# A change to a kernel

A Trainium2 kernel in raw Bass for eight cores. Each change is traced through the code before it is run; then its result is given, and at the end why.

## The kernel

This version passes the check below. Parts that the changes do not touch are left out, as marked.

~~~python
from contextlib import ExitStack
import concourse.bass as bass
from concourse import mybir
ALU = mybir.AluOpType
ACT = mybir.ActivationFunctionType
AX = mybir.AxisListType
F32 = mybir.dt.float32
F32R = mybir.dt.float32r
I32 = mybir.dt.int32
CORES = 8
P = 128
R = 512 // CORES
H = 1024
KT = H // P
KH = KT // 2
NF = 8
NPAIR = 6
NG = NF // 2
NE = NF + 2
D1, D2, DC = 512, 256, 16
BANK = 512
SQ = 32
HALVES = ((0, KH), (KH, KH))
QUARTERS = ((0, KH), (KT, KH), (KH, KH), (KT + KH, KH))
def by_rows(layer, parts):
# ... lines 26 to 41 stand in the diff
SEL_N1, SEL_N2, SEL_A1, SEL_O1, SEL_Z, SEL_T1, SEL_T2 = range(7)
N_SEL = 7
EXTRA_ROWS = 16
LO_AT = 32
EK = LO_AT + EXTRA_ROWS
X_BIAS, X_WD = 0, H
X_W = X_WD + D1
# ... lines 49 to 65 stand in the diff
        def place(name, shape, dt, at=None):
            size = 4
            for n in shape[1:]:
                size *= n
            if at is None:
                at = used[0]
                used[0] += (size + 31) // 32 * 32
            return nc.alloc_sbuf_tensor_at(name, shape, dt, offset=at)
# ... lines 74 to 78 left out
        w_raw = place("w_raw", [P, RAW_RING, UNIT], F32, at_ring)
        w_lo = place("w_lo", [P, RAW_RING, UNIT], F32R, at_ring)
        w_hi = place("w_hi", [P, HI_RING, UNIT], F32R)
# ... lines 82 to 86 left out
        e_rows = [place(f"e_rows{g}", [P, H], F32, at_rows[g]) for g in range(NG)]
        rest = e_rows[0]
        or1 = place("or1", [P, 2, KT, 2, R], F32R)
        entries = place("entries", [P, KT, NE, R], F32)
        rows_a = place("rows_a", [P, H], F32)
        rows_b = place("rows_b", [P, H], F32, at_rows[2])
        t_rows = place("t_rows", [P, H], F32)
        at_st = area(3 * KT * 2 * R * 4)
        and2 = place("and2", [P, KT, 2, R], F32R, at_st)
# ... lines 96 to 102 stand in the diff
        con = place("con", [P, C_COLS], F32)
        w3_sb = place("w3_sb", [R, D2], F32)
        y_terms = place("y_terms", [R, D2], F32)
        y = place("y", [R, SQ], F32)
# ... lines 107 to 138 stand in the diff
        tps = [ctx.enter_context(nc.psum_tensor(f"tps{i}", [P, KT, P], F32)) for i in range(2)]
        def halved(h):
            return slice(h * KH, (h + 1) * KH)
        sums = [[t[:, h * KH:h * KH + KH // 2, :].rearrange("p k (j b) -> p (k j) b", j=2) for h in range(2)] for t in tps]
        ident = con[:, C_IDENT:C_IDENT + P]
        half_sum = con[:, C_SUM:C_SUM + R]
        field_no = con[:, C_FIELD_NO:C_FIELD_NO + NF]
        pair_fields = ints_f[:, I_FIELD + 2:I_FIELD + NF]
        n0, n1 = ints_f[:, I_FIELD:I_FIELD + 1], ints_f[:, I_FIELD + 1:I_FIELD + 2]
        def sem(name):
            return ctx.enter_context(nc.semaphore(name))
        ints_in, consts_in, w3_in = sem("ints_in"), sem("consts_in"), sem("w3_in")
        extras_zero, extras_in = sem("extras_zero"), sem("extras_in")
        raw_in = [sem(f"raw_in{i}") for i in range(RAW_RING)]
        hi_set, lo_set, unit_used = sem("hi_set"), sem("lo_set"), sem("unit_used")
        extras_hi, extras_lo = sem("extras_hi"), sem("extras_lo")
# ... lines 155 to 170 stand in the diff
        block = ctx.enter_context(nc.Block())
        @block.sync
        def _(sp):
            sp.dma_start(ints_i[:], ints).then_inc(ints_in, 16)
# ... lines 175 to 187 stand in the diff
            sp.wait_ge(stored_second, 16)
        @block.gpsimd
        def _(pool):
# ... lines 191 to 197 stand in the diff
            def bank(a, b):
                return acc[a][:, b * BANK:(b + 1) * BANK]
            def part_of(x, part, k0):
                return lambda i: x[:, part, k0 + i, :]
# ... lines 202 to 218 stand in the diff
                for k in range(h * KH, (h + 1) * KH):
                    ins = pe.transpose(tp[:, k, :], rows[:, k * P:(k + 1) * P], ident)
                ins.then_inc(done, 1)
            def summed_transposes(dst, rows, done):
                for k in range(KH):
                    ins = pe.matmul(dst[:, k, :], rows[:, k * P:(k + 1) * P], half_sum, start=True, stop=True)
                ins.then_inc(done, 1)
            def busy(n):
                for _ in range(n):
# ... lines 228 to 242 stand in the diff
                              start=h == 0 and k == 0, stop=False)
                lo_pass(u, bank(0, b), part_of(x, HI, h * KH))
                if h == 1:
# ... lines 246 to 254 stand in the diff
            for i in range(4):
                u, h, b = U_N2 + i, i // 2, i % 2
                pe.wait_ge(hid_hi, h + 1)
                hi_pass(u, bank(1, b), part_of(hid, HI, h * KH))
                lo_pass(u, bank(1, b), part_of(hid, HI, h * KH))
                if i == 0:
# ... lines 261 to 270 stand in the diff
                u, q, b = U_A1 + i, i // 2, i % 2
                xs, k0 = and1[q % 2], q // 2 * KH
                pe.wait_ge(slot_hi, 2 * q + 2)
# ... lines 274 to 279 stand in the diff
                hi_pass(u, bank(0, b), part_of(xs, LO, k0), q == 3).then_inc(unit_used, 1)
            for b in range(2):
                bias(bank(1, b), BANK, b, SEL_O1)
            for i in range(8):
                u, q, b = U_O1 + i, i // 2, i % 2
                pe.wait_ge(slot_hi, 9 + q % 2)
                pe.wait_ge(slot_lo, 9 + q % 2)
                xs = both_of(or1[:, q % 2], q // 2 * KH)
                hi_pass(u, bank(1, b), xs)
                lo_pass(u, bank(1, b), xs, q == 3).then_inc(unit_used, 1)
# ... lines 290 to 294 left out
            for i in range(4):
# ... lines 296 to 298 left out
                xs = both_of(and2, h * KH)
                hi_pass(u, bank(0, b), xs)
                lo_pass(u, bank(0, b), xs).then_inc(unit_used, 1)
                if i in (1, 2):
# ... lines 303 to 354 stand in the diff
                act.activation(rows[:, cols], acc[a][:, cols], func).then_inc(ready, 1)
            def entry_hi(dst, entry, tiles, ready):
                act.copy(dst, entries[:, tiles, bass.ds(entry, 1), :]).then_inc(ready, 1)
# ... lines 358 to 386 stand in the diff
            weights_hi(6)
            act.wait_ge(hid_tp, 1)
            act.copy(hid[:, HI, halved(0), :], tps[0][:, halved(0), :]).then_inc(hid_hi, 1)
            read_out(rows_a, 0, 1, ACT.Relu, U_N1 + 4, n1_rows)
            weights_hi(7)
# ... lines 392 to 399 stand in the diff
            act.wait_ge(t_set[0], 1)
            for j in range(2):
                entry_hi(halves_of(and1[0])[:, halved(0), j:j + 1, :], slot[2 * j], halved(0), slot_hi)
            read_out(t_rows, 1, 1, ACT.Tanh, U_N2 + 4, n2_rows)
            for j in range(2):
                entry_hi(halves_of(and1[1])[:, halved(0), j:j + 1, :], slot[2 * j + 1], halved(0), slot_hi)
# ... lines 406 to 419 left out
            for h in range(2):
                act.wait_ge(and_tp, h + 1)
                act.copy(and2[:, halved(h), HI, :], sums[0][h]).then_inc(and_hi, 1)
                weights_hi(20 + h)
            for u in range(22, U_A2 + 2):
                weights_hi(u)
            for b in range(2):
                if b == 0:
# ... lines 428 to 452 stand in the diff
        def _(dve):
            links = [0]
            def link(ins):
                links[0] += 1
# ... lines 457 to 465 stand in the diff
            def halves_of(x, part):
# ... lines 467 to 541 stand in the diff
            dve.wait_ge(hid_hi, 1)
            dve.tensor_tensor(hid[:, LO, halved(0), :], tps[0][:, halved(0), :], hid[:, HI, halved(0), :].bitcast(F32),
                              ALU.subtract).then_inc(hid_lo, 1)
            weights_lo(7)
# ... lines 546 to 554 stand in the diff
                    entry_lo(halves_of(and1[g], LO)[:, halved(h), j:j + 1, :], halves_of(and1[g], HI)[:, halved(h), j:j + 1, :],
                             slot[2 * j + g], halved(h), slot_lo)
            and_lo_part(0, 0)
            and_lo_part(1, 0)
            dve.wait_ge(t_tp, 2)
            dve.tensor_copy(entries[:, halved(1), NF:NE, :].rearrange("p k j b -> p k (j b)"), tps[1][:, halved(1), :]).then_inc(t_set[1], 1)
# ... lines 561 to 572 left out
            for h in range(2):
                dve.wait_ge(and_hi, h + 1)
                dve.tensor_tensor(and2[:, halved(h), LO, :], sums[0][h], and2[:, halved(h), HI, :].bitcast(F32),
                                  ALU.subtract).then_inc(and_lo, 1)
                weights_lo(20 + h)
            weights_lo(22)
            add_rest(NG)
            for u in range(23, U_A2 + 4):
                weights_lo(u)
            for h in range(2):
                dve.wait_ge(or_hi, h + 1)
# ... lines 584 to 616 stand in the diff
            dve.transpose(y_row[:], y[:]).then_inc(y_set, 1)
def kernel(**inputs):
    import numpy as np
    import concourse.bacc as bacc
    from concourse.bass_utils import run_bass_kernel_spmd
    a = {n: np.asarray(v) for n, v in inputs.items()}
    tables = [a[f"tbl_{f}"] for f in range(NF)]
# ... lines 624 to 633 stand in the diff
    for kind, row, n in ((SEL_O1, B_O1, 1), (SEL_Z, B_A2, 2), (SEL_Z, B_O2, 1), (SEL_T1, B_T1, 1), (SEL_T2, B_T2, 1)):
        times[row, kind, 0] = n
    biases = np.zeros((EXTRA_ROWS, H), np.float32)
    for row, b in ((B_N1, rec["bn1"]), (B_N2, rec["bn2"]), (B_A1, rec["ba1"]), (B_O1, rec["bo1"]), (B_A2, rec["ba2"]),
# ... lines 638 to 648 stand in the diff
        rows = slice(c * R, (c + 1) * R)
# ... lines 650 to 661 stand in the diff
    results = run_bass_kernel_spmd(nc, in_maps, core_ids=list(range(CORES))).results
    return np.concatenate([r["out"] for r in results], axis=0)
~~~

## The check

Each version is built for the chip and then run in the instruction-level simulator with its race detector on. The run must end, and the outputs must be finite and agree with the reference within bounds. A version can fail by a data race, a semaphore race, a deadlock, NaN or inf, wrong values, a read of memory that it has not written, or a refusal by the build. The simulator fills memory that was never written with NaN and refuses most reads of bytes that still belong to an earlier tile.

## Change 1, to the kernel above

~~~diff
--- before.py
+++ after.py
@@ -26,16 +26,23 @@
     return [(layer, k, n, c, BANK) for k, n in parts for c in (0, BANK)]
 UNITS = (by_rows("n1", HALVES) + by_rows("n2", HALVES) + by_rows("a1", QUARTERS) + by_rows("o1", QUARTERS)
          + by_rows("a2", HALVES)
-         + [("o2", 0, KH, 0, BANK), ("o2", KH, KH, 0, BANK), ("o2", 0, KH, BANK, BANK), ("o2", 4, 2, BANK, BANK),
-            ("o2", 6, 2, BANK, BANK)]
-         + [("t1", 0, KH, 0, D1), ("t1", 4, 2, 0, D1), ("t1", 6, 1, 0, D1), ("t1", 7, 1, 0, D1)]
-         + [("t2", 0, D1 // P, 0, D2)])
+         + [("o2", 0, KH, 0, BANK), ("o2", 4, 2, 0, BANK), ("o2", 6, 2, 0, BANK)]
+         + [("o2", k, n, BANK, BANK) for k, n in ((0, 2), (2, 2), (4, 2), (6, 1), (7, 1))]
+         + [("t1", k, n, 0, D1) for k, n in ((0, 2), (2, 2), (4, 2), (6, 1), (7, 1))])
 N_UNIT = len(UNITS)
-FIRST = {name: [v[0] for v in UNITS].index(name) for name in ("n1", "n2", "a1", "o1", "a2", "o2", "t1", "t2")}
-U_N1, U_N2, U_A1, U_O1, U_A2, U_O2, U_T1, U_T2 = FIRST.values()
+FIRST = {name: [v[0] for v in UNITS].index(name) for name in ("n1", "n2", "a1", "o1", "a2", "o2", "t1")}
+U_N1, U_N2, U_A1, U_O1, U_A2, U_O2, U_T1 = FIRST.values()
+U_Z1 = U_O2 + 3
+DIRECT = (U_Z1 + 3, U_Z1 + 4, U_T1 + 4)
+SPLIT = [u for u in range(N_UNIT) if u not in DIRECT]
+IN_TURN = list(range(U_Z1 + 2)) + [U_Z1 + 3, U_Z1 + 4, U_Z1 + 2, U_T1, U_T1 + 1, U_T1 + 4, U_T1 + 2, U_T1 + 3]
+USED = {u: n + 1 for n, u in enumerate(IN_TURN)}
 UNIT = KH * BANK
 RAW_RING = 9
 HI_RING = 4
+T2_AT = 20
+def split_no(u):
+    return SPLIT.index(u)
 def unit_columns(u):
     return UNITS[u][2] * UNITS[u][4]
 B_N1, B_N2, B_A1, B_O1, B_A2, B_O2, B_T1, B_T2 = range(8)
@@ -49,17 +56,17 @@
 X_DENSE = X_W
 X_TIMES = X_DENSE + R
 X_COLS = X_TIMES + 2 * N_SEL
-I_IDS = 0
-I_OFFS = I_IDS + NG
-I_FIELD = I_OFFS + NG
+I_IDS, I_FIELD = 0, NF
 I_MINE = I_FIELD + NF
 I_COLS = I_MINE + 1
 C_IDENT, C_SUM = 0, P
 C_FIELD_NO = C_SUM + R
-C_SECOND = C_FIELD_NO + NF
+C_OFFS = C_FIELD_NO + NF
+C_PLACE = C_OFFS + NF
+C_SECOND = C_PLACE + NG
 C_COLS = C_SECOND + 1
 WARM_UP, BUSY_SHORT, BUSY_LONG = 36, 4, 6
-def program(nc, table, ints, consts, extras, w3, stream, out):
+def program(nc, table, ints, consts, extras, w3, stream, wt2, out):
     V = table.shape[0]
     with ExitStack() as ctx:
         used = [(nc.sbuf_base + 63) // 64 * 64]
@@ -96,7 +103,10 @@
         or2 = place("or2", [P, KT, 2, R], F32R, at_st + KT * 2 * R * 4)
         z = place("z", [P, KT, 2, R], F32R, at_st + 2 * KT * 2 * R * 4)
         extras_raw = place("extras_raw", [EK, X_COLS], F32, at_st)
-        h1 = place("h1", [P, D1 // P * 2 + 1, R], F32R)
+        or2_last = place("or2_last", [P, 2, R], F32)
+        z_last = place("z_last", [P, R], F32)
+        h1 = place("h1", [P, D1 // P, R], F32)
+        t2 = place("t2", [P, D1 // P, D2], F32)
         ex = place("ex", [EK, X_W], F32R)
         sel = place("sel", [EK, N_SEL, P], F32R)
         dense = place("dense", [EK, 2, R], F32R)
@@ -107,32 +117,43 @@
         y_row = place("y_row", [R, SQ], F32)
         ints_i = place("ints_i", [P, I_COLS], I32)
         ints_f = place("ints_f", [P, I_COLS], F32)
+        row_no = place("row_no", [P, NF], F32)
+        same = place("same", [P, 1], F32)
+        wrap = place("wrap", [P, 1], F32)
+        step = place("step", [P, 1], F32)
+        second = place("second", [P, 1], F32)
+        mine = place("mine", [P, 1], F32)
+        mine_pick = place("mine_pick", [P, NF], F32)
+        mine_row = place("mine_row", [P, 1], F32)
+        mine_idx = place("mine_idx", [P, 1], I32)
+        is_second = place("is_second", [P, NF], F32)
+        field_le0 = place("field_le0", [P, NF], F32)
+        field_le1 = place("field_le1", [P, NF], F32)
+        is_n0 = place("is_n0", [P, NF], F32)
+        is_n1 = place("is_n1", [P, NF], F32)
+        first_two = place("first_two", [P, NF], F32)
+        in_not = place("in_not", [P, NF], F32)
+        order = place("order", [P, NF], F32)
+        placed = place("placed", [P, NF], F32)
+        entry_of = place("entry_of", [P, NF], F32)
+        gathered = place("gathered", [P, NG, NF], F32)
+        picked = place("picked", [P, NG, NF], F32)
+        e_row = place("e_row", [P, NG], F32)
         e_idx = place("e_idx", [P, NG], I32)
-        slot_n0 = place("slot_n0", [P, NPAIR], F32)
-        slot_n1 = place("slot_n1", [P, NPAIR], F32)
-        slot_in = place("slot_in", [P, NPAIR], F32)
-        slot_up = place("slot_up", [P, NPAIR], F32)
-        slot_add = place("slot_add", [P, NPAIR], F32)
+        slot_is = place("slot_is", [P, NPAIR, NF], F32)
+        slot_pick = place("slot_pick", [P, NPAIR, NF], F32)
         slot_no = place("slot_no", [P, NPAIR], F32)
         slot_entry = place("slot_entry", [P, NPAIR], I32)
-        slot_is = place("slot_is", [P, NPAIR, NF], F32)
-        is_n0 = place("is_n0", [P, NF], F32)
-        is_n1 = place("is_n1", [P, NF], F32)
-        in_not = place("in_not", [P, NF], F32)
         paired = place("paired", [P, NF], F32)
-        unpaired = place("unpaired", [P, NF], F32)
         n_paired = place("n_paired", [P, 1], F32)
         count = place("count", [P, 1], F32)
         inv_count = place("inv_count", [P, 1], F32)
         used_up = place("used_up", [P, NF], F32)
         alone = place("alone", [P, NF], F32)
+        alone_pick = place("alone_pick", [P, NG, NF], F32)
         w_rest = place("w_rest", [P, NG], F32)
-        is_mine = place("is_mine", [P, NF], F32)
+        t_alone = place("t_alone", [P, NF], F32)
         t_pick = place("t_pick", [P, NF], F32)
-        t_sum = place("t_sum", [P, 1], F32)
-        same = place("same", [P, 1], F32)
-        again = place("again", [P, 1], F32)
-        t_once = place("t_once", [P, 1], F32)
         w_t = place("w_t", [P, 1], F32)
         nc.sbuf_tensor("fence", [P, used[0] - nc.sbuf_base], mybir.dt.uint8).__enter__()
         acc = [ctx.enter_context(nc.psum_tensor(f"acc{i}", [P, H], F32)) for i in range(2)]
@@ -155,16 +176,18 @@
         prep, idx_set, entry_set = sem("prep"), sem("idx_set"), sem("entry_set")
         rows_in = [sem(f"rows_in{g}") for g in range(NG)]
         rest_added = sem("rest_added")
+        t2_in = sem("t2_in")
+        x_tp, x_hi, x_lo, x_kept = sem("x_tp"), sem("x_hi"), sem("x_lo"), sem("x_kept")
         emb_tp, emb_set = sem("emb_tp"), [sem("emb_set0"), sem("emb_set1")]
-        x_hi, x_lo = sem("x_hi"), sem("x_lo")
         n1_rows, hid_tp, hid_hi, hid_lo = sem("n1_rows"), sem("hid_tp"), sem("hid_hi"), sem("hid_lo")
         n2_rows, t_tp, t_set = sem("n2_rows"), sem("t_tp"), [sem("t_set0"), sem("t_set1")]
         slot_hi, slot_lo = sem("slot_hi"), sem("slot_lo")
         a1_rows, and_tp, and_hi, and_lo = sem("a1_rows"), sem("and_tp"), sem("and_hi"), sem("and_lo")
         o1_rows, or_tp, or_hi, or_lo = sem("o1_rows"), sem("or_tp"), sem("or_hi"), sem("or_lo")
+        or_last, z_end = sem("or_last"), sem("z_end")
         z_rows, z_tp, z_hi, z_lo = sem("z_rows"), sem("z_tp"), sem("z_hi"), sem("z_lo")
         t1_rows = sem("t1_rows")
-        h1_tp, h1_hi, h1_lo, h1_pad = sem("h1_tp"), sem("h1_hi"), sem("h1_lo"), sem("h1_pad")
+        h1_tp, h1_set, t2_done = sem("h1_tp"), sem("h1_set"), sem("t2_done")
         y_zero, y_summed, y_set = sem("y_zero"), sem("y_summed"), sem("y_set")
         stored, stored_second = sem("stored"), sem("stored_second")
         HI, LO = 0, 1
@@ -175,13 +198,18 @@
             at = 0
             for u in range(N_UNIT):
                 n = unit_columns(u)
-                if u in (1, 2):
-                    sp.wait_ge(rows_in[u], 16)
                 if u >= RAW_RING:
-                    sp.wait_ge(unit_used, u - RAW_RING + 1)
+                    sp.wait_ge(unit_used, USED[u - RAW_RING])
                 sp.dma_start(w_raw[:, u % RAW_RING, 0:n],
                              stream[at:at + P * n].rearrange("(p c) -> p c", p=P)).then_inc(raw_in[u % RAW_RING], 16)
                 at += P * n
+                if u == 0:
+                    sp.wait_ge(extras_zero, 1)
+                    for row in (0, LO_AT):
+                        sp.dma_start(extras_raw[row:row + EXTRA_ROWS, :], extras).then_inc(extras_in, 16)
+                if u == T2_AT:
+                    sp.dma_start(t2[:], wt2.rearrange("(k p) n -> p k n", p=P)).then_inc(t2_in, 16)
+                    sp.dma_start(w3_sb[:], w3).then_inc(w3_in, 16)
             sp.wait_ge(y_set, 1)
             sp.dma_start(out[0:SQ, :].rearrange("b o -> o b"), y_row[0:1, :]).then_inc(stored, 16)
             sp.wait_ge(stored, 16)
@@ -191,7 +219,12 @@
             pool.memset(extras_raw[0:LO_AT, :], 0.0).then_inc(extras_zero, 1)
             pool.wait_ge(idx_set, 1)
             for g in range(NG):
-                pool.indirect_dma_start(e_rows[g][:], None, table, bass.IndirectOffsetOnAxis(ap=e_idx[:, g:g + 1], axis=0),
+                if g == 1:
+                    pool.wait_ge(idx_set, 2)
+                if g > 0:
+                    pool.wait_ge(raw_in[g], 16)
+                idx = e_idx[:, g:g + 1] if g > 0 else mine_idx[:]
+                pool.indirect_dma_start(e_rows[g][:], None, table, bass.IndirectOffsetOnAxis(ap=idx, axis=0),
                                         bounds_check=V - 1, oob_is_err=False).then_inc(rows_in[g], 16)
         @block.tensor
         def _(pe):
@@ -202,17 +235,20 @@
             def both_of(x, k0):
                 return lambda i: x[:, k0 + i].rearrange("p j b -> p (j b)")
             def hi_pass(u, dst, x_of, stop=False):
-                pe.wait_ge(hi_set, u + 1)
+                pe.wait_ge(hi_set, split_no(u) + 1)
                 _, _, tiles, _, n = UNITS[u]
                 for i in range(tiles):
-                    ins = pe.matmul(dst, x_of(i), w_hi[:, u % HI_RING, i * n:(i + 1) * n], start=False, stop=stop and i == tiles - 1)
+                    ins = pe.matmul(dst, x_of(i), w_hi[:, split_no(u) % HI_RING, i * n:(i + 1) * n], start=False, stop=stop and i == tiles - 1)
                 return ins
             def lo_pass(u, dst, x_of, stop=False):
-                pe.wait_ge(lo_set, u + 1)
+                pe.wait_ge(lo_set, split_no(u) + 1)
                 _, _, tiles, _, n = UNITS[u]
                 for i in range(tiles):
                     ins = pe.matmul(dst, x_of(i), w_lo[:, u % RAW_RING, i * n:(i + 1) * n], start=False, stop=stop and i == tiles - 1)
                 return ins
+            def direct(u, dst, x, stop=False):
+                pe.wait_ge(raw_in[u % RAW_RING], 16 * (u // RAW_RING + 1))
+                return pe.matmul(dst[0:R, :], x, w_raw[:, u % RAW_RING, 0:UNITS[u][4]], start=False, stop=stop)
             def bias(dst, n, b, kind, start=True):
                 pe.matmul(dst, sel[:, kind, :], ex[:, X_BIAS + b * BANK:X_BIAS + b * BANK + n], start=start, stop=False)
             def transposes(tp, rows, h, done):
@@ -228,15 +264,18 @@
                     pe.transpose(tps[1][:, KT - 1, :], ident, ident)
             pe.wait_ge(consts_in, 16)
             busy(WARM_UP)
-            for g in range(NG):
+            def embedded(g):
                 pe.wait_ge(rows_in[g], 16)
                 for h in range(2):
-                    if g >= 2:
+                    if g > 1:
                         pe.wait_ge(emb_set[h], g - 1)
-                    transposes(tps[g % 2], e_rows[g], h, emb_tp)
+                    transposes(tps[1], e_rows[g], h, emb_tp)
+            pe.wait_ge(rows_in[0], 16)
+            for h in range(2):
+                transposes(tps[0], e_rows[0], h, x_tp)
             for i in range(4):
                 u, h, b = U_N1 + i, i // 2, i % 2
-                pe.wait_ge(x_hi, 2 * h + 2)
+                pe.wait_ge(x_hi, h + 1)
                 pe.wait_ge(hi_set, u + 1)
                 for k in range(KH):
                     pe.matmul(bank(0, b), x[:, HI, h * KH + k, :], w_hi[:, u % HI_RING, k * BANK:(k + 1) * BANK],
@@ -246,9 +285,10 @@
                     pe.wait_ge(extras_lo, 1)
                     bias(bank(0, b), BANK, b, SEL_N1, start=False)
                 if i == 3:
+                    pe.wait_ge(x_kept, 2)
                     pe.wait_ge(n1_rows, 1)
                     transposes(tps[0], rows_a, 0, hid_tp)
-                pe.wait_ge(x_lo, 2 * h + 2)
+                pe.wait_ge(x_lo, h + 1)
                 hi_pass(u, bank(0, b), part_of(x, LO, h * KH), h == 1).then_inc(unit_used, 1)
             for b in range(2):
                 bias(bank(1, b), BANK, b, SEL_N2)
@@ -261,10 +301,13 @@
                     pe.wait_ge(n1_rows, 2)
                     transposes(tps[0], rows_a, 1, hid_tp)
                 if i == 3:
+                    pe.wait_ge(emb_set[0], NG - 1)
                     pe.wait_ge(n2_rows, 1)
                     transposes(tps[1], t_rows, 0, t_tp)
                 pe.wait_ge(hid_lo, h + 1)
                 hi_pass(u, bank(1, b), part_of(hid, LO, h * KH), h == 1).then_inc(unit_used, 1)
+                if i < NG - 1:
+                    embedded(i + 1)
             for b in range(2):
                 bias(bank(0, b), BANK, b, SEL_A1)
             for i in range(8):
@@ -274,6 +317,7 @@
                 hi_pass(u, bank(0, b), part_of(xs, HI, k0))
                 lo_pass(u, bank(0, b), part_of(xs, HI, k0))
                 if i == 0:
+                    pe.wait_ge(emb_set[1], NG - 1)
                     pe.wait_ge(n2_rows, 2)
                     transposes(tps[1], t_rows, 1, t_tp)
                 pe.wait_ge(slot_lo, 2 * q + 2)
@@ -303,52 +347,58 @@
                     pe.wait_ge(o1_rows, i)
                     summed_transposes(sums[1][i - 1], rows_b[:, (i - 1) * BANK:i * BANK], or_tp)
             bias(bank(1, 0), D1, 0, SEL_T1)
-            for u in range(U_O2, U_T1):
-                _, k0, _, c0, _ = UNITS[u]
-                b = c0 // BANK
+            pe.matmul(bank(1, 0), dense[:].rearrange("p j b -> p (j b)"), ex[:, X_WD:X_WD + D1], start=False, stop=False)
+            def two_passes(u, dst, xs, stop=False):
+                hi_pass(u, dst, xs)
+                return lo_pass(u, dst, xs, stop)
+            for u in range(U_O2, U_Z1):
+                k0 = UNITS[u][1]
                 pe.wait_ge(or_hi, k0 // KH + 1)
                 pe.wait_ge(or_lo, k0 // KH + 1)
-                xs = both_of(or2, k0)
-                last = u in (U_O2 + 1, U_T1 - 1)
-                hi_pass(u, bank(0, b), xs)
-                lo_pass(u, bank(0, b), xs, last).then_inc(unit_used, 1)
-                if u == U_O2 + 2:
-                    pe.wait_ge(z_rows, 1)
-                    summed_transposes(sums[0][0], rows_a[:, 0:BANK], z_tp)
-            pe.matmul(bank(1, 0), dense[:].rearrange("p j b -> p (j b)"), ex[:, X_WD:X_WD + D1], start=False, stop=False)
-            for u in range(U_T1, U_T2):
-                _, k0, _, _, _ = UNITS[u]
-                if u == U_T1 + 1:
-                    pe.wait_ge(z_rows, 2)
-                    summed_transposes(sums[0][1], rows_a[:, BANK:H], z_tp)
-                pe.wait_ge(z_hi, k0 // KH + 1)
-                pe.wait_ge(z_lo, k0 // KH + 1)
-                xs = both_of(z, k0)
-                hi_pass(u, bank(1, 0), xs)
-                lo_pass(u, bank(1, 0), xs, u == U_T2 - 1).then_inc(unit_used, 1)
+                two_passes(u, bank(0, 0), both_of(or2, k0), u == U_Z1 - 1).then_inc(unit_used, 1)
+            two_passes(U_Z1, bank(0, 1), both_of(or2, 0)).then_inc(unit_used, 1)
+            pe.wait_ge(z_rows, 1)
+            summed_transposes(sums[0][0], rows_a[:, 0:BANK], z_tp)
+            two_passes(U_Z1 + 1, bank(0, 1), both_of(or2, 2)).then_inc(unit_used, 1)
+            pe.wait_ge(or_last, 1)
+            direct(U_Z1 + 3, bank(0, 1), or2_last[:, 0, :]).then_inc(unit_used, 1)
+            direct(U_Z1 + 4, bank(0, 1), or2_last[:, 1, :]).then_inc(unit_used, 1)
+            two_passes(U_Z1 + 2, bank(0, 1), both_of(or2, 4), True).then_inc(unit_used, 1)
+            pe.wait_ge(z_rows, 2)
+            summed_transposes(sums[0][1], rows_a[:, BANK:H], z_tp)
+            for u in (U_T1, U_T1 + 1):
+                pe.wait_ge(z_hi, 1)
+                pe.wait_ge(z_lo, 1)
+                two_passes(u, bank(1, 0), both_of(z, UNITS[u][1])).then_inc(unit_used, 1)
+            pe.wait_ge(z_end, 1)
+            direct(U_T1 + 4, bank(1, 0), z_last[:]).then_inc(unit_used, 1)
+            for u in (U_T1 + 2, U_T1 + 3):
+                pe.wait_ge(z_hi, 2)
+                pe.wait_ge(z_lo, 2)
+                two_passes(u, bank(1, 0), both_of(z, UNITS[u][1]), u == U_T1 + 3).then_inc(unit_used, 1)
             top2 = acc[1][:, BANK:BANK + D2]
             bias(top2, D2, 0, SEL_T2)
             busy(BUSY_SHORT)
-            pe.wait_ge(t1_rows, 1)
-            summed_transposes(sums[1][0], rows_b[:, 0:D1], h1_tp)
+            for b in range(2):
+                pe.wait_ge(t1_rows, b + 1)
+                for k in range(2 * b, 2 * b + 2):
+                    ins = pe.matmul(sums[1][0][:, k, :], rows_b[:, k * P:(k + 1) * P], half_sum, start=True, stop=True)
+            ins.then_inc(h1_tp, 1)
             busy(BUSY_LONG)
-            pe.wait_ge(h1_pad, 1)
-            pe.wait_ge(h1_hi, 1)
-            pe.wait_ge(h1_lo, 1)
-            def h1_of(part):
-                return lambda k: h1[:, 2 * k + part:2 * k + part + 2, :].rearrange("p j b -> p (j b)")
-            hi_pass(U_T2, top2, h1_of(HI))
-            hi_pass(U_T2, top2, h1_of(LO))
-            lo_pass(U_T2, top2, h1_of(HI), True).then_inc(unit_used, 1)
+            pe.wait_ge(t2_in, 16)
+            pe.wait_ge(h1_set, 1)
+            for k in range(D1 // P):
+                ins = pe.matmul(top2[0:R, :], h1[:, k, :], t2[:, k, :], start=False, stop=k == D1 // P - 1)
+            ins.then_inc(t2_done, 1)
         @block.scalar
         def _(act):
             act.dma_start(con[:], consts).then_inc(consts_in, 16)
             def weights_hi(u):
                 act.wait_ge(raw_in[u % RAW_RING], 16 * (u // RAW_RING + 1))
-                if u >= HI_RING:
-                    act.wait_ge(unit_used, u - HI_RING + 1)
+                if split_no(u) >= HI_RING:
+                    act.wait_ge(unit_used, USED[SPLIT[split_no(u) - HI_RING]])
                 n = unit_columns(u)
-                act.copy(w_hi[:, u % HI_RING, 0:n], w_raw[:, u % RAW_RING, 0:n]).then_inc(hi_set, 1)
+                act.copy(w_hi[:, split_no(u) % HI_RING, 0:n], w_raw[:, u % RAW_RING, 0:n]).then_inc(hi_set, 1)
             def read_out(rows, a, b, func, after, ready):
                 cols = slice(b * BANK, (b + 1) * BANK)
                 act.wait_ge(unit_used, after)
@@ -358,29 +408,25 @@
             def halves_of(x):
                 return x[:, HI].rearrange("p k (j b) -> p k j b", j=2)
             weights_hi(0)
-            act.dma_start(extras_raw[LO_AT:EK, :], extras).then_inc(extras_in, 16)
-            act.wait_ge(extras_zero, 1)
-            act.dma_start(extras_raw[0:EXTRA_ROWS, :], extras).then_inc(extras_in, 16)
-            act.dma_start(w3_sb[:], w3.partition_broadcast(R)).then_inc(w3_in, 16)
-            act.wait_ge(ints_in, 16)
-            field = [act.value_load(ints_i[0:1, I_FIELD + j:I_FIELD + j + 1], min_val=0, max_val=NF - 1) for j in range(2)]
-            act.wait_ge(entry_set, 1)
-            slot = [act.value_load(slot_entry[0:1, s:s + 1], min_val=0, max_val=NE - 1) for s in range(NPAIR)]
-            for g in range(NG):
-                act.wait_ge(emb_tp, 2 * g + 1)
-                act.copy(entries[:, halved(0), 2 * g:2 * g + 2, :].rearrange("p k j b -> p k (j b)"),
-                         tps[g % 2][:, halved(0), :]).then_inc(emb_set[0], 1)
-            for h in range(2):
-                act.wait_ge(emb_set[h], NG)
-                for j in range(2):
-                    entry_hi(halves_of(x)[:, halved(h), j:j + 1, :], field[j], halved(h), x_hi)
-                weights_hi(1 + h)
-            weights_hi(3)
             act.wait_ge(extras_in, 32)
             act.copy(ex[:], extras_raw[:, 0:X_W])
             act.copy(sel[:].rearrange("p s (j b) -> p (s j) b", j=2),
                      extras_raw[:, X_TIMES:X_COLS].unsqueeze(2).broadcast_to([EK, 2 * N_SEL, R]))
             act.copy(dense[:, HI, :], extras_raw[:, X_DENSE:X_DENSE + R]).then_inc(extras_hi, 1)
+            act.wait_ge(entry_set, 1)
+            slot = [act.value_load(slot_entry[0:1, s:s + 1], min_val=0, max_val=NE - 1) for s in range(NPAIR)]
+            weights_hi(1)
+            for h in range(2):
+                act.wait_ge(x_tp, h + 1)
+                act.copy(x[:, HI, halved(h), :], tps[0][:, halved(h), :]).then_inc(x_hi, 1)
+            weights_hi(2)
+            weights_hi(3)
+            act.wait_ge(x_lo, 1)
+            act.copy(entries[:, halved(0), 0:2, :].rearrange("p k j b -> p k (j b)"), tps[0][:, halved(0), :]).then_inc(x_kept, 1)
+            def embedded(g):
+                act.wait_ge(emb_tp, 2 * g - 1)
+                act.copy(entries[:, halved(0), 2 * g:2 * g + 2, :].rearrange("p k j b -> p k (j b)"),
+                         tps[1][:, halved(0), :]).then_inc(emb_set[0], 1)
             weights_hi(4)
             weights_hi(5)
             read_out(rows_a, 0, 0, ACT.Relu, U_N1 + 3, n1_rows)
@@ -392,8 +438,11 @@
             act.wait_ge(hid_tp, 2)
             act.copy(hid[:, HI, halved(1), :], tps[0][:, halved(1), :]).then_inc(hid_hi, 1)
             weights_hi(8)
+            embedded(1)
             weights_hi(9)
+            embedded(2)
             read_out(t_rows, 1, 0, ACT.Tanh, U_N2 + 3, n2_rows)
+            embedded(3)
             weights_hi(10)
             act.wait_ge(t_tp, 1)
             act.copy(entries[:, halved(0), NF:NE, :].rearrange("p k j b -> p k (j b)"), tps[1][:, halved(0), :]).then_inc(t_set[0], 1)
@@ -428,25 +477,27 @@
                     act.wait_ge(rest_added, NG)
                 read_out(rows_b, 1, b, ACT.Copy, U_O1 + 7 + b, o1_rows)
                 weights_hi(U_A2 + 2 + b)
-            for h in range(2):
-                act.wait_ge(or_tp, h + 1)
-                act.activation(or2[:, halved(h), HI, :], sums[1][h], ACT.Relu).then_inc(or_hi, 1)
-                weights_hi(U_O2 + h)
-            for u in range(U_O2 + 2, U_T1 + 1):
+            act.wait_ge(or_tp, 1)
+            act.activation(or2[:, halved(0), HI, :], sums[1][0], ACT.Relu).then_inc(or_hi, 1)
+            weights_hi(U_O2)
+            act.wait_ge(or_tp, 2)
+            act.activation(or2[:, halved(1), HI, :], sums[1][1], ACT.Relu).then_inc(or_hi, 1)
+            weights_hi(U_O2 + 1)
+            for u in range(U_O2 + 2, U_Z1 + 3):
                 weights_hi(u)
             act.wait_ge(z_tp, 1)
             act.copy(z[:, halved(0), HI, :], sums[0][0]).then_inc(z_hi, 1)
-            weights_hi(U_T1 + 1)
+            weights_hi(U_T1)
             act.wait_ge(z_tp, 2)
             act.copy(z[:, halved(1), HI, :], sums[0][1]).then_inc(z_hi, 1)
-            weights_hi(U_T1 + 2)
-            weights_hi(U_T1 + 3)
-            act.wait_ge(unit_used, U_T2)
-            act.copy(rows_b[:, 0:D1], acc[1][:, 0:D1]).then_inc(t1_rows, 1)
-            weights_hi(U_T2)
+            for u in range(U_T1 + 1, U_T1 + 4):
+                weights_hi(u)
+            act.wait_ge(unit_used, N_UNIT)
+            for b in range(2):
+                cols = slice(b * D1 // 2, (b + 1) * D1 // 2)
+                act.copy(rows_b[:, cols], acc[1][:, cols]).then_inc(t1_rows, 1)
             act.wait_ge(h1_tp, 1)
-            act.activation(h1[:, 0:2 * D1 // P, :].rearrange("p (k j) b -> p k j b", j=2)[:, :, HI, :], sums[1][0],
-                           ACT.Relu).then_inc(h1_hi, 1)
+            act.activation(h1[:], sums[1][0], ACT.Relu).then_inc(h1_set, 1)
             act.wait_ge(y_set, 1)
             act.dma_start(out[SQ:R, :].rearrange("b o -> o b"), y_row[SQ:SQ + 1, :]).then_inc(stored_second, 16)
         @block.vector
@@ -457,9 +508,9 @@
                 ins.then_inc(prep, 1)
                 dve.wait_ge(prep, links[0])
             def weights_lo(u):
-                dve.wait_ge(hi_set, u + 1)
+                dve.wait_ge(hi_set, split_no(u) + 1)
                 n = unit_columns(u)
-                dve.tensor_tensor(w_lo[:, u % RAW_RING, 0:n], w_raw[:, u % RAW_RING, 0:n], w_hi[:, u % HI_RING, 0:n].bitcast(F32),
+                dve.tensor_tensor(w_lo[:, u % RAW_RING, 0:n], w_raw[:, u % RAW_RING, 0:n], w_hi[:, split_no(u) % HI_RING, 0:n].bitcast(F32),
                                   ALU.subtract).then_inc(lo_set, 1)
             def entry_lo(dst, hi, entry, tiles, ready):
                 dve.tensor_tensor(dst, entries[:, tiles, bass.ds(entry, 1), :], hi.bitcast(F32), ALU.subtract).then_inc(ready, 1)
@@ -467,75 +518,86 @@
                 return x[:, part].rearrange("p k (j b) -> p k j b", j=2)
             def add_rest(n):
                 if n == 0:
-                    dve.wait_ge(emb_tp, 2)
+                    dve.wait_ge(x_tp, 2)
                     ins = dve.tensor_scalar(rest[:], rest[:], w_rest[:, 0:1], None, ALU.mult)
                 else:
                     dve.wait_ge(rest_added, n)
                     if n < NG:
                         dve.wait_ge(rows_in[n], 16)
-                        dve.wait_ge(emb_tp, 2 * n + 2)
+                        dve.wait_ge(emb_tp, 2 * n)
                     else:
                         dve.wait_ge(n2_rows, 2)
                     rows, w = (e_rows[n], w_rest[:, n:n + 1]) if n < NG else (t_rows, w_t)
                     ins = dve.scalar_tensor_tensor(out=rest[:], in0=rows[:], scalar=w[:, 0:1], in1=rest[:],
                                                    op0=ALU.mult, op1=ALU.add)
                 ins.then_inc(rest_added, 1)
-            dve.memset(h1[:, 2 * D1 // P, :].bitcast(F32), 0.0).then_inc(h1_pad, 1)
             dve.memset(y[:], 0.0).then_inc(y_zero, 1)
             dve.wait_ge(ints_in, 16)
-            dve.tensor_tensor(e_idx[:], ints_i[:, I_IDS:I_IDS + NG], ints_i[:, I_OFFS:I_OFFS + NG], ALU.add).then_inc(idx_set, 1)
             link(dve.tensor_copy(ints_f[:], ints_i[:]))
-            dve.tensor_scalar(slot_n0[:], pair_fields, n0, None, ALU.is_equal)
-            dve.tensor_scalar(slot_up[:], pair_fields, -1.0, float(NE - 1), ALU.mult, ALU.add)
-            link(dve.tensor_scalar(slot_n1[:], pair_fields, n1, None, ALU.is_equal))
-            link(dve.tensor_tensor(slot_in[:], slot_n0[:], slot_n1[:], ALU.max))
-            link(dve.tensor_tensor(slot_add[:], slot_in[:], slot_up[:], ALU.mult))
-            link(dve.tensor_tensor(slot_add[:], slot_add[:], slot_n0[:], ALU.subtract))
-            link(dve.tensor_tensor(slot_no[:], slot_add[:], pair_fields, ALU.add))
-            dve.tensor_copy(slot_entry[:], slot_no[:]).then_inc(entry_set, 1)
+            dve.tensor_tensor(same[:], n0, n1, ALU.is_equal)
+            link(dve.tensor_scalar(wrap[:], n1, float(NF - 1), float(-NF), ALU.is_ge, ALU.mult))
+            link(dve.scalar_tensor_tensor(out=step[:], in0=wrap[:], scalar=1.0, in1=same[:], op0=ALU.add, op1=ALU.mult))
             dve.wait_ge(consts_in, 16)
+            dve.tensor_tensor(row_no[:], ints_f[:, I_IDS:I_IDS + NF], con[:, C_OFFS:C_OFFS + NF], ALU.add)
+            dve.tensor_tensor(second[:], n1, step[:], ALU.add)
+            link(dve.scalar_tensor_tensor(out=mine[:], in0=step[:], scalar=con[:, C_SECOND:C_SECOND + 1],
+                                          in1=ints_f[:, I_MINE:I_MINE + 1], op0=ALU.mult, op1=ALU.add))
+            link(dve.scalar_tensor_tensor(out=mine_pick[:], in0=field_no, scalar=mine[:, 0:1], in1=row_no[:],
+                                          op0=ALU.is_equal, op1=ALU.mult))
+            link(dve.tensor_reduce(mine_row[:], mine_pick[:], AX.X, ALU.add))
+            dve.tensor_copy(mine_idx[:], mine_row[:]).then_inc(idx_set, 1)
             dve.tensor_scalar(is_n0[:], field_no, n0, None, ALU.is_equal)
             dve.tensor_scalar(is_n1[:], field_no, n1, None, ALU.is_equal)
-            dve.tensor_tensor(same[:], n0, n1, ALU.is_equal)
-            dve.tensor_scalar(is_mine[:], field_no, ints_f[:, I_MINE:I_MINE + 1], None, ALU.is_equal)
+            dve.tensor_scalar(is_second[:], field_no, second[:, 0:1], None, ALU.is_equal)
+            dve.tensor_scalar(field_le1[:], field_no, second[:, 0:1], None, ALU.is_le)
+            link(dve.scalar_tensor_tensor(out=field_le0[:], in0=field_no, scalar=n0, in1=field_no, op0=ALU.is_le, op1=ALU.add))
+            dve.tensor_tensor(in_not[:], is_n0[:], is_n1[:], ALU.max)
+            dve.tensor_tensor(first_two[:], is_n0[:], is_second[:], ALU.add)
+            link(dve.tensor_tensor(order[:], field_le0[:], field_le1[:], ALU.add))
+            link(dve.scalar_tensor_tensor(out=placed[:], in0=first_two[:], scalar=0.0, in1=order[:], op0=ALU.is_equal, op1=ALU.mult))
+            link(dve.tensor_tensor(placed[:], placed[:], is_second[:], ALU.add))
+            link(dve.tensor_tensor(gathered[:], con[:, C_PLACE:C_PLACE + NG].unsqueeze(2).broadcast_to([P, NG, NF]),
+                                   placed[:].unsqueeze(1).broadcast_to([P, NG, NF]), ALU.is_equal))
+            link(dve.tensor_tensor(picked[:], gathered[:], row_no[:].unsqueeze(1).broadcast_to([P, NG, NF]), ALU.mult))
+            link(dve.tensor_reduce(e_row[:], picked[:], AX.X, ALU.add))
+            dve.tensor_copy(e_idx[:], e_row[:]).then_inc(idx_set, 1)
+            dve.scalar_tensor_tensor(out=entry_of[:], in0=in_not[:], scalar=float(NF), in1=placed[:], op0=ALU.mult, op1=ALU.add)
             link(dve.tensor_tensor(slot_is[:], pair_fields.unsqueeze(2).broadcast_to([P, NPAIR, NF]),
                                    field_no.unsqueeze(1).broadcast_to([P, NPAIR, NF]), ALU.is_equal))
-            dve.tensor_tensor(in_not[:], is_n0[:], is_n1[:], ALU.max)
-            dve.scalar_tensor_tensor(out=again[:], in0=same[:], scalar=-1.0, in1=con[:, C_SECOND:C_SECOND + 1], op0=ALU.mult, op1=ALU.mult)
+            link(dve.tensor_tensor(slot_pick[:], slot_is[:], entry_of[:].unsqueeze(1).broadcast_to([P, NPAIR, NF]), ALU.mult))
+            link(dve.tensor_reduce(slot_no[:], slot_pick[:], AX.X, ALU.add))
+            dve.tensor_copy(slot_entry[:], slot_no[:]).then_inc(entry_set, 1)
             link(dve.tensor_reduce(paired[:], slot_is[:].rearrange("p s f -> p f s"), AX.X, ALU.max))
-            dve.tensor_scalar(unpaired[:], paired[:], -1.0, 1.0, ALU.mult, ALU.add)
             dve.tensor_tensor(used_up[:], paired[:], in_not[:], ALU.max)
+            dve.tensor_tensor(t_alone[:], in_not[:], paired[:], ALU.is_gt)
             link(dve.tensor_reduce(n_paired[:], paired[:], AX.X, ALU.add))
-            dve.tensor_tensor(t_pick[:], is_mine[:], unpaired[:], ALU.mult)
             link(dve.tensor_scalar(count[:], n_paired[:], -1.0, float(NF + NPAIR // 2), ALU.mult, ALU.add))
-            dve.tensor_reduce(t_sum[:], t_pick[:], AX.X, ALU.add)
             link(dve.reciprocal(inv_count[:], count[:]))
-            dve.scalar_tensor_tensor(out=t_once[:], in0=again[:], scalar=1.0, in1=inv_count[:], op0=ALU.add, op1=ALU.mult)
-            link(dve.tensor_scalar(alone[:], used_up[:], 0.0, inv_count[:, 0:1], ALU.is_equal, ALU.mult))
-            by_pair = alone[:].rearrange("p (g j) -> p g j", j=2)
-            dve.tensor_tensor(w_t[:], t_sum[:], t_once[:], ALU.mult)
-            dve.tensor_copy(w_rest[0:R, :], by_pair[0:R, :, 0])
-            link(dve.tensor_copy(w_rest[R:P, :], by_pair[R:P, :, 1]))
-            field = [dve.value_load(ints_i[0:1, I_FIELD + j:I_FIELD + j + 1], min_val=0, max_val=NF - 1) for j in range(2)]
+            dve.tensor_scalar(alone[:], used_up[:], 0.0, inv_count[:, 0:1], ALU.is_equal, ALU.mult)
+            link(dve.scalar_tensor_tensor(out=t_pick[:], in0=t_alone[:], scalar=inv_count[:, 0:1], in1=gathered[:, 0, :],
+                                          op0=ALU.mult, op1=ALU.mult))
+            link(dve.tensor_tensor(alone_pick[:], gathered[:], alone[:].unsqueeze(1).broadcast_to([P, NG, NF]), ALU.mult))
+            dve.tensor_reduce(w_t[:], t_pick[:], AX.X, ALU.add)
+            link(dve.tensor_reduce(w_rest[:], alone_pick[:], AX.X, ALU.add))
             dve.wait_ge(entry_set, 1)
             slot = [dve.value_load(slot_entry[0:1, s:s + 1], min_val=0, max_val=NE - 1) for s in range(NPAIR)]
             weights_lo(0)
-            for g in range(NG):
-                dve.wait_ge(emb_tp, 2 * g + 2)
-                dve.tensor_copy(entries[:, halved(1), 2 * g:2 * g + 2, :].rearrange("p k j b -> p k (j b)"),
-                                tps[g % 2][:, halved(1), :]).then_inc(emb_set[1], 1)
-            for h in range(2):
-                dve.wait_ge(emb_set[h], NG)
-                for j in range(2):
-                    dve.wait_ge(x_hi, 2 * h + j + 1)
-                    entry_lo(halves_of(x, LO)[:, halved(h), j:j + 1, :], halves_of(x, HI)[:, halved(h), j:j + 1, :],
-                             field[j], halved(h), x_lo)
-                weights_lo(1 + h)
-            weights_lo(3)
             dve.wait_ge(extras_hi, 1)
             dve.tensor_tensor(dense[:, LO, :], extras_raw[:, X_DENSE:X_DENSE + R], dense[:, HI, :].bitcast(F32), ALU.subtract)
             dve.tensor_tensor(ex[LO_AT:EK, :], extras_raw[LO_AT:EK, 0:X_W], ex[LO_AT:EK, :].bitcast(F32),
                               ALU.subtract).then_inc(extras_lo, 1)
+            for h in range(2):
+                dve.wait_ge(x_hi, h + 1)
+                dve.tensor_tensor(x[:, LO, halved(h), :], tps[0][:, halved(h), :], x[:, HI, halved(h), :].bitcast(F32),
+                                  ALU.subtract).then_inc(x_lo, 1)
+            weights_lo(1)
+            weights_lo(2)
+            weights_lo(3)
+            dve.tensor_copy(entries[:, halved(1), 0:2, :].rearrange("p k j b -> p k (j b)"), tps[0][:, halved(1), :]).then_inc(x_kept, 1)
+            def embedded(g):
+                dve.wait_ge(emb_tp, 2 * g)
+                dve.tensor_copy(entries[:, halved(1), 2 * g:2 * g + 2, :].rearrange("p k j b -> p k (j b)"),
+                                tps[1][:, halved(1), :]).then_inc(emb_set[1], 1)
             weights_lo(4)
             weights_lo(5)
             weights_lo(6)
@@ -546,9 +608,9 @@
             dve.wait_ge(hid_hi, 2)
             dve.tensor_tensor(hid[:, LO, halved(1), :], tps[0][:, halved(1), :], hid[:, HI, halved(1), :].bitcast(F32),
                               ALU.subtract).then_inc(hid_lo, 1)
-            weights_lo(8)
-            weights_lo(9)
-            weights_lo(10)
+            for u in range(8, 11):
+                weights_lo(u)
+                embedded(u - 7)
             def and_lo_part(g, h):
                 for j in range(2):
                     dve.wait_ge(slot_hi, 4 * h + 2 * g + j + 1)
@@ -584,33 +646,31 @@
                 dve.scalar_tensor_tensor(out=or2[:, halved(h), LO, :], in0=sums[1][h], scalar=0.0,
                                          in1=or2[:, halved(h), HI, :].bitcast(F32), op0=ALU.max, op1=ALU.subtract).then_inc(or_lo, 1)
                 weights_lo(U_O2 + h)
+            dve.tensor_scalar(or2_last[:], sums[1][1][:, 2:KH, :], 0.0, None, ALU.max).then_inc(or_last, 1)
             weights_lo(U_O2 + 2)
+            weights_lo(U_Z1)
             def z_read_out(b, after):
                 cols = slice(b * BANK, (b + 1) * BANK)
                 dve.wait_ge(unit_used, after)
                 dve.scalar_tensor_tensor(out=rows_a[:, cols], in0=acc[0][:, cols], scalar=inv_count[:, 0:1], in1=rest[:, cols],
                                          op0=ALU.mult, op1=ALU.add).then_inc(z_rows, 1)
+            def z_lo_part(h):
+                dve.wait_ge(z_hi, h + 1)
+                dve.tensor_tensor(z[:, halved(h), LO, :], sums[0][h], z[:, halved(h), HI, :].bitcast(F32), ALU.subtract).then_inc(z_lo, 1)
             dve.wait_ge(rest_added, NG + 1)
-            z_read_out(0, U_O2 + 2)
-            weights_lo(U_O2 + 3)
-            weights_lo(U_O2 + 4)
+            z_read_out(0, USED[U_Z1 - 1])
+            weights_lo(U_Z1 + 1)
+            weights_lo(U_Z1 + 2)
+            z_lo_part(0)
+            z_read_out(1, USED[U_Z1 + 2])
             weights_lo(U_T1)
-            dve.wait_ge(z_hi, 1)
-            dve.tensor_tensor(z[:, halved(0), LO, :], sums[0][0], z[:, halved(0), HI, :].bitcast(F32), ALU.subtract).then_inc(z_lo, 1)
-            z_read_out(1, U_T1)
-            weights_lo(U_T1 + 1)
-            dve.wait_ge(z_hi, 2)
-            dve.tensor_tensor(z[:, halved(1), LO, :], sums[0][1], z[:, halved(1), HI, :].bitcast(F32), ALU.subtract).then_inc(z_lo, 1)
-            weights_lo(U_T1 + 2)
-            weights_lo(U_T1 + 3)
-            weights_lo(U_T2)
-            dve.wait_ge(h1_hi, 1)
-            h1_parts = h1[:, 0:2 * D1 // P, :].rearrange("p (k j) b -> p k j b", j=2)
-            dve.scalar_tensor_tensor(out=h1_parts[:, :, LO, :], in0=sums[1][0], scalar=0.0,
-                                     in1=h1_parts[:, :, HI, :].bitcast(F32), op0=ALU.max, op1=ALU.subtract).then_inc(h1_lo, 1)
+            z_lo_part(1)
+            dve.tensor_copy(z_last[:], sums[0][1][:, KH - 1, :]).then_inc(z_end, 1)
+            for u in range(U_T1 + 1, U_T1 + 4):
+                weights_lo(u)
             dve.wait_ge(y_zero, 1)
             dve.wait_ge(w3_in, 16)
-            dve.wait_ge(unit_used, N_UNIT)
+            dve.wait_ge(t2_done, 1)
             dve.scalar_tensor_tensor(out=y_terms[:], in0=acc[1][0:R, BANK:BANK + D2], scalar=0.0, in1=w3_sb[:],
                                      op0=ALU.max, op1=ALU.mult, accum_out=y[:, 0:1]).then_inc(y_summed, 1)
             dve.wait_ge(y_summed, 1)
@@ -624,10 +684,9 @@
     offsets = np.cumsum([0] + [t.shape[0] for t in tables[:-1]])
     rec = {n: a["L0_rec_" + n] for n in ("Wn1", "bn1", "Wn2", "bn2", "Wa1", "ba1", "Wa2", "ba2", "Wo1", "bo1", "Wo2", "bo2")}
     fields = np.concatenate([a["L0_rec_not_idx"], a["L0_rec_and_pairs"].reshape(-1), a["L0_rec_or_pairs"].reshape(-1)])
-    def by_place(v):
-        return np.concatenate([v[:, 0::2], v[:, 1::2]], axis=0)
-    second = np.repeat(np.arange(2), R)[:, None]
-    consts = np.concatenate([np.eye(P), np.tile(np.eye(R), (2, 1)), np.tile(np.arange(NF), (P, 1)), second], axis=1).astype(np.float32)
+    places = np.repeat(np.arange(NF).reshape(NG, 2).T, R, axis=0)
+    consts = np.concatenate([np.eye(P), np.tile(np.eye(R), (2, 1)), np.tile(np.arange(NF), (P, 1)),
+                             np.tile(offsets, (P, 1)), places, places[:, :1]], axis=1).astype(np.float32)
     times = np.zeros((EXTRA_ROWS, N_SEL, 2), np.float32)
     for kind, row in ((SEL_N1, B_N1), (SEL_N2, B_N2), (SEL_A1, B_A1)):
         times[row, kind, :] = 1
@@ -638,11 +697,11 @@
                    (B_O2, rec["bo2"]), (B_T1, a["b_top1"]), (B_T2, a["b_top2"])):
         biases[row, :b.shape[0]] = b
     weights = {"n1": rec["Wn1"], "n2": rec["Wn2"], "a1": rec["Wa1"], "o1": rec["Wo1"], "a2": rec["Wa2"], "o2": rec["Wo2"],
-               "t1": a["W_top1"][:H], "t2": a["W_top2"]}
+               "t1": a["W_top1"][:H]}
     parts = [weights[name][k * P:(k + n) * P, c:c + m].reshape(n, P, m).transpose(1, 0, 2).reshape(-1) for name, k, n, c, m in UNITS]
     shared = {
-        "table": np.concatenate(tables), "consts": consts, "w3": np.ascontiguousarray(a["W_top3"].reshape(-1)),
-        "stream": np.concatenate(parts),
+        "table": np.concatenate(tables), "consts": consts, "w3": np.tile(a["W_top3"].reshape(1, -1), (R, 1)),
+        "stream": np.concatenate(parts), "wt2": a["W_top2"],
     }
     in_maps = []
     for c in range(CORES):
@@ -650,12 +709,11 @@
         ids = a["ids"][rows]
         in_maps.append({
             **shared,
-            "ints": np.concatenate([by_place(ids), by_place(np.tile(offsets, (R, 1))), np.tile(fields, (P, 1)),
-                                    np.repeat(fields[:2], R)[:, None]], axis=1).astype(ids.dtype),
+            "ints": np.concatenate([np.tile(ids, (2, 1)), np.tile(fields, (P, 1)), np.repeat(fields[:2], R)[:, None]], axis=1),
             "extras": np.concatenate([biases, a["W_top1"][H:], a["dense_ctx"][rows].T, times.reshape(EXTRA_ROWS, -1)], axis=1),
         })
     nc = bacc.Bacc("TRN2", target_bir_lowering=False, num_devices=1)
-    order = ("table", "ints", "consts", "extras", "w3", "stream")
+    order = ("table", "ints", "consts", "extras", "w3", "stream", "wt2")
     args = [nc.dram_tensor(n, in_maps[0][n].shape, mybir.dt.from_np(in_maps[0][n].dtype), kind="ExternalInput").ap() for n in order]
     out = nc.dram_tensor("out", (R, 1), F32, kind="ExternalOutput").ap()
     program(nc, *args, out)
~~~

### Trace

1. Hunks in order.
- UNITS: o2 becomes 3+5 units, t1 becomes 5, t2 leaves the stream. New DIRECT, SPLIT, IN_TURN, USED.
- Constants: ints hold all 8 ids; con gains offsets and places.
- Buffers: or2_last, z_last, F32 h1, t2, small index tiles. Semaphores t2_in, x_tp, x_kept, or_last, z_end, h1_set, t2_done.
- SP: loads extras, t2, w3; waits on USED.
- Pool: two-stage gather.
- PE: e_rows[0] feeds x directly; the others are transposed inside n2 through tps[1]; three direct fp32 units; fp32 t2.
- ACT, DVE: matching reorder, new field-order arithmetic. Host: new consts, ints, w3, wt2.

2. Numbering. U_A2=24, U_O2=28, U_Z1=31, U_T1=36, N_UNIT=41; DIRECT=(34,35,40). IN_TURN is 0..32,34,35,33,36,37,40,38,39, which has 41 members, so USED[33]=36, USED[40]=39, USED[39]=41. PE's increments come as 28,29,30,31,32,34,35,33,36,37,40,38,39, the same order.

3. Do the hi and lo counts match? Split numbers are 31,32,33 for u=31,32,33 and 34..37 for u=36..39. ACT copies 28,29,30..33,36,37..39; DVE subtracts 28,29,30,31,32,33,36,37..39. Both are in split order. Hi slot for u=36 is 34%4=2, waiting on USED[30]=31; u=39 is slot 1, waiting on USED[33]=36. The slot's former reader is covered each time.

4. Raw ring. Unit 40 goes to slot 4 after USED[31]=32; `direct` waits raw_in[4] for 16*5=80, set by units 4,13,22,31,40. Unit 34: slot 7, 64, from 7,16,25,34. Unit 35: slot 8, 64. Correct. Could Pool's `raw_in[g]` wait at 16 be met by a wrong increment? The second DMA on raw_in[1] (unit 10) is issued after unit_used 2, which follows ACT's wait for unit 1's full 16. Only unit 1 brings it to 16.

5. Index arithmetic. step = (wrap+1)*same: 0 for distinct fields, 1 for equal ones, -7 if n1=7. second = n1+step. order = f+(f<=n0)+(f<=second). For n0=2, second=5: f=0→2, 1→3, 3→4, 4→5, 6→6, 7→7, with 2→0 and 5→1: a bijection. places gives [0,2,4,6] and [1,3,5,7] by half, so group 0 holds n0 and second, the same rows as mine_idx. With n0==n1, in_not is set only for n0, so a pair slot naming it becomes entry 8; second stays raw entry 1. t_alone is 0 for second, so its unwanted t row gets weight 0. Highest entry is 8+1=9, inside NE=10.

6. Same-engine reads on DVE need a wait. row_no and second precede linked mine; mine_pick follows. is_n0, is_n1, is_second, field_le1 precede linked field_le0. in_not and first_two precede linked order. entry_of precedes linked slot_is before slot_pick reads it. used_up and t_alone precede linked n_paired; alone precedes linked t_pick before alone_pick. w_t precedes linked w_rest. DVE is a strict FIFO, so each link covers the unlinked ones ahead of it.

7. x path in tps[0]. PE writes halves in two banks with x_tp. ACT reads half h, then x_hi; DVE reads half h after x_hi h+1. ACT's second read of half 0 waits x_lo 1, so no collision with DVE. DVE's second read of half 1 comes after x_hi 2, and ACT does not return there. PE waits x_kept 2 before the hid transposes. ACT reaches x_kept through weights_hi(1..3), which need no unit_used (ring of 4). No cycle.

8. tps[1] path. embedded(1) is the first use after warm-up; g=2,3 wait emb_set[h]>=g-1. emb_tp is 2g-1 after half 0 and 2g after half 1, matching ACT and DVE. At i==3 PE waits emb_set[0]>=3: ACT does read_out at unit_used 7, already given by unit 6, then embedded(3) on emb_tp 5. PE's embedded(3) half 1 needs emb_set[1]>=2, which DVE gives before weights_lo(10). DVE's weights_lo(10) needs ACT's weights_hi(10), after emb_tp 5, which half 0 raises first. Closes without a cycle. At a1 i==0, emb_set[1]>=3 comes from DVE after emb_tp 6.

9. entries readers. ACT's and1 copies wait t_set[0], raised after all of its half-0 writes. DVE raises t_set[1] after its half-1 writes. ACT's wait for t_set[1] is in left-out lines. add_rest(0..3) is also in left-out lines after t_tp 2, where emb_tp is already 6.

10. End of kernel. After unit 31 PE waits z_rows 1; DVE has done weights_lo(31) and needs unit_used 31. Units 32, 34, 35, 33 follow; DVE supplies lo 32, 33, then z_lo_part(0) on z_hi 1, then z_read_out(1,36). ACT waits z_tp 1 after weights_hi(33), which needs 30. Then z_tp 2, z_hi 2, weights 37..39 at 32,33,36. All are reachable. Reads of bank (0,0) overlap writes of (0,1) only.

11. Direct units. or2_last holds relu of tiles 6,7 and z_last tile 7, matching their weight rows. They add into partitions 0..63 of a bank opened on 128; the later half_sum adds both halves, so one full contribution is right. Operands are both F32, written by DVE or DMA. or_last and z_end precede their reads. Bits were set by the bias matmul, so these add.

12. t1 and t2. ACT copies after unit_used 41; both halves wait t1_rows. busy writes the other half bank of tps[1], long after or_last. h1 [P,4,64] matches sums[1][0]. T2 bias opens top2, the fp32 matmuls add into rows 0..63, and DVE waits t2_done. h1_pad's removal fits, as no reader needs padding.

13. Extras. SP waits extras_zero before both DMAs; ACT waits 32; DVE waits extras_hi. dense is used later than extras_lo.

14. Host. consts has 128+64+8+8+4+1=213 columns, equal to C_COLS; ints 17. Dropping astype leaves int32 only if the field arrays are int32; the old cast was needed for the int64 offsets. setup_inputs is not printed. Float row numbers are exact below 2^24.

15. Space. Growth is h1 -1280, t2 +4096, or2_last and z_last +768, plus about 1 KiB of small tiles. The total cannot be formed with lines left out.

16. No fault found. The riskiest access is embedded(g) overwriting tps[1], closed by `pe.wait_ge(emb_set[h], g - 1)` and the two NG - 1 waits. What remains open is unseen space and the ids dtype. The forecast is that the version passes.

Verdict before the run: it passes the check (chance of passing: 84 in 100).

### Result

The version passed the check. It also gave the right result on a Trainium2 chip.

## Why change 1 passed

A near version failed with a data race:

~~~text
PsumBankConflict: PSUM bank conflict (core 0): Activation READ(tps0) and the earlier DVE READ(tps0) both use PSUM bank 4, partitions 0-31, and nothing orders them: the earlier instruction is DVE instruction #45 and engine Activation is only synchronized with DVE instructions through #30.
Prior Instruction I-1324 : DVE TensorTensor wait:S[x_hi]>=1 out=[dt.float32r@x_52_set+1024:[[2048, 128], [1, 512]]] in=[dt.float32@tps0_set:[[1024, 128], [1, 512]], dt.float32@x_52_set:[[2048, 128], [1, 512]]] op=AluOpType.subtract  update:S[x_lo]++1
[cut]
~~~

From that version to this one:

~~~diff
--- before.py
+++ after.py
@@ -422,4 +422,5 @@
             weights_hi(2)
             weights_hi(3)
+            act.wait_ge(x_lo, 1)
             act.copy(entries[:, halved(0), 0:2, :].rearrange("p k j b -> p k (j b)"), tps[0][:, halved(0), :]).then_inc(x_kept, 1)
             def embedded(g):
@@ -483,5 +484,4 @@
             act.activation(or2[:, halved(1), HI, :], sums[1][1], ACT.Relu).then_inc(or_hi, 1)
             weights_hi(U_O2 + 1)
-            act.activation(or2_last[:], sums[1][1][:, 2:KH, :], ACT.Relu).then_inc(or_last, 1)
             for u in range(U_O2 + 2, U_Z1 + 3):
                 weights_hi(u)
@@ -491,5 +491,4 @@
             act.wait_ge(z_tp, 2)
             act.copy(z[:, halved(1), HI, :], sums[0][1]).then_inc(z_hi, 1)
-            act.copy(z_last[:], sums[0][1][:, KH - 1, :]).then_inc(z_end, 1)
             for u in range(U_T1 + 1, U_T1 + 4):
                 weights_hi(u)
@@ -648,4 +647,5 @@
                                          in1=or2[:, halved(h), HI, :].bitcast(F32), op0=ALU.max, op1=ALU.subtract).then_inc(or_lo, 1)
                 weights_lo(U_O2 + h)
+            dve.tensor_scalar(or2_last[:], sums[1][1][:, 2:KH, :], 0.0, None, ALU.max).then_inc(or_last, 1)
             weights_lo(U_O2 + 2)
             weights_lo(U_Z1)
@@ -666,4 +666,5 @@
             weights_lo(U_T1)
             z_lo_part(1)
+            dve.tensor_copy(z_last[:], sums[0][1][:, KH - 1, :]).then_inc(z_end, 1)
             for u in range(U_T1 + 1, U_T1 + 4):
                 weights_lo(u)
~~~

The place that could most easily have broken is one PSUM bank of `tps`, read by both ACT and DVE. ACT reads half 0 of `tps[0]` for `x[:, HI]`. DVE reads it after `dve.wait_ge(x_hi, h + 1)`. ACT then reads it again for `entries`. `act.wait_ge(x_lo, 1)` puts that third read after DVE's subtraction.

The near version lacks this line. Its message names exactly that pair: Activation READ(tps0) against the DVE TensorTensor that waits for `x_hi` 1 and raises `x_lo`, in bank 4. Two reads are enough for a conflict. The message shows this, and the Trainium skill's PSUM page says the same of the chip: ScalarE and VectorE reads of one bank and quadrant collide.

The near version's other two ACT reads have the same form: `or2_last` from `sums[1][1]` beside DVE's `or_lo` read, and `z_last` from `sums[0][1]` beside DVE's `z_lo` read. They are likely conflicts too, but no run shows them. Here both are DVE instructions, `dve.tensor_scalar(or2_last[:], ...)` and `dve.tensor_copy(z_last[:], ...)`. ACT's own reads of those banks end before `or_hi` 2 and `z_hi` 2, which DVE waits for.

DVE's second read of `tps[0]` half 1 follows `x_hi` 2, after ACT's only read of that half before the `hid` transposes, which wait for `x_kept` 2.

The trace in hindsight. The forecast was right. Step 7 decided it: "ACT's second read of half 0 waits x_lo 1, so no collision with DVE". The counts of steps 2 to 4, 10, 14 and 15 recount the same.

On the ordering of these two buffers, step 11 asked only whether `or_last` and `z_end` precede PE's reads. It did not ask which other engine reads the same bank, the risk that the DVE placement removes. Step 16 ranked `tps[1]` reuse as riskiest and passed over these shared reads.

Step 9 rested partly on left-out lines for `t_set[1]` and `add_rest`. The pass settles the open doubts about space and the ids dtype.

To carry over. When a change adds another ACT or DVE read of a PSUM tile that both engines already read, check for a wait that orders it after the other engine's latest read of that bank, or for its placement on the engine that reads last.
